# Pacing the GpSimd row gathers of the edge loops against the previous tile's gathers

A Trainium2 kernel in raw Bass, reviewed for correctness before it was run.

## The reference

~~~python
import numpy as np
import jax
import jax.numpy as jnp
def _softmax(x, axis=-1):
    return jax.nn.softmax(x, axis=axis)
def _gelu(x):
    return jax.nn.gelu(x, approximate=True)
def _silu(x):
    return jax.nn.silu(x)
def _sigmoid(x):
    return jax.nn.sigmoid(x)
def _layernorm(x, axis=-1, eps=1e-05):
    m = jnp.mean(x, axis=axis, keepdims=True)
    v = jnp.var(x, axis=axis, keepdims=True)
    return (x - m) / jnp.sqrt(v + eps)
def _scatter_add(tgt, idx, src, axis=0):
    return tgt.at[idx].add(src)
def _segment_sum(src, seg, n):
    return jax.ops.segment_sum(src, seg, n)
kernel_name = 'mk_gnn_resnorm_d2_gnn_r8_67eeed'
def setup_inputs(seed: int=0):
    np.random.seed(seed)
    _w = jnp.asarray
    def _rec_inputs():
        import jax
        import jax.numpy as jnp
        _gk = jax.random.key(seed)
        x = -0.0009044 + 1 * jax.random.normal(jax.random.fold_in(_gk, 1), (12500, 16), jnp.float32)
        _s = jax.random.randint(jax.random.fold_in(_gk, 2), (200000,), 0, 12500, jnp.int32)
        _d = jax.random.randint(jax.random.fold_in(_gk, 3), (200000,), 0, 12500, jnp.int32)
        _loop = jnp.arange(12500, dtype=jnp.int32)
        src = jnp.concatenate([_s, _d, _loop])
        dst = jnp.concatenate([_d, _s, _loop])
        _o = jnp.argsort(dst, stable=True)
        src = src[_o]
        dst = dst[_o]
        edge_attr_8 = -0.00019784 + 0.999804 * jax.random.normal(jax.random.fold_in(_gk, 12), (412500, 8), jnp.float32)
        edge_weight = jax.random.uniform(jax.random.fold_in(_gk, 14), (412500,), jnp.float32, 0.0, 1)
        return (x, src, dst, edge_attr_8, edge_weight)
    x, src, dst, edge_attr_8, edge_weight = _rec_inputs()
    def _L0_gnn_setup():
        import jax, jax.numpy as jnp
        import numpy as np
        N_NODES = 12500
        N_EDGES = 400000
        F_IN = 16
        F_HID = 32
        def _gcn_conv(x, row, col, edge_w, W, b, num_nodes):
            loop = jnp.arange(num_nodes)
            r = jnp.concatenate([row, loop])
            c = jnp.concatenate([col, loop])
            ew = jnp.concatenate([edge_w, jnp.ones((num_nodes,), dtype=edge_w.dtype)])
            deg = jax.ops.segment_sum(ew, c, num_segments=num_nodes)
            dis = jnp.where(deg > 0, jax.lax.rsqrt(deg), 0.0)
            norm = dis[r] * ew * dis[c]
            xw = x @ W.T
            msg = xw[r] * norm[:, None]
            out = jax.ops.segment_sum(msg, c, num_segments=num_nodes)
            return out + b
        key = jax.random.key(seed)
        ks = jax.random.split(key, 8)
        x = jax.random.normal(ks[0], (N_NODES, F_IN), dtype=jnp.float32)
        edge_index = jax.random.randint(ks[1], (2, N_EDGES), 0, N_NODES, dtype=jnp.int64)
        edge_w = jax.random.uniform(ks[2], (N_EDGES,), dtype=jnp.float32)
        W1 = jax.random.normal(ks[3], (F_HID, F_IN), dtype=jnp.float32) * 0.1
        b1 = jax.random.normal(ks[4], (F_HID,), dtype=jnp.float32) * 0.1
        W2 = jax.random.normal(ks[5], (F_IN, F_HID), dtype=jnp.float32) * 0.1
        b2 = jax.random.normal(ks[6], (F_IN,), dtype=jnp.float32) * 0.1
        return {'x': x, 'edge_index': edge_index, 'edge_w': edge_w, 'W1': W1, 'b1': b1, 'W2': W2, 'b2': b2, 'num_nodes': N_NODES}
    _L0_gnn_all = _L0_gnn_setup()
    _L0_gnn_in = {k: v for k, v in _L0_gnn_all.items() if k in ('W1', 'b1', 'W2', 'b2')}
    del _L0_gnn_all
    def _L1_gnn_setup():
        import jax, jax.numpy as jnp
        import numpy as np
        N = 6250
        E = 100000
        S = 2
        D_NODE_IN, D_EDGE_IN, D, H, D_OUT = (16, 8, 64, 64, 16)
        LN_EPS = 1e-05
        def _mlp(x, w0, b0, w1, b1):
            return jax.nn.silu(x @ w0 + b0) @ w1 + b1
        def _ln(x, g, b):
            m = jnp.mean(x, axis=-1, keepdims=True)
            v = jnp.var(x, axis=-1, keepdims=True)
            return (x - m) * jax.lax.rsqrt(v + LN_EPS) * g + b
        key = jax.random.key(seed)
        ks = iter(jax.random.split(key, 40))
        p = lambda shape: jax.random.normal(next(ks), shape, dtype=jnp.float32) * 0.1
        inp = {'node_feat': jax.random.normal(next(ks), (N, D_NODE_IN), dtype=jnp.float32), 'edge_feat': jax.random.normal(next(ks), (E, D_EDGE_IN), dtype=jnp.float32), 'senders': jax.random.randint(next(ks), (E,), 0, N, dtype=jnp.int32), 'receivers': jax.random.randint(next(ks), (E,), 0, N, dtype=jnp.int32), 'node_enc_w0': p((D_NODE_IN, H)), 'node_enc_b0': p((H,)), 'node_enc_w1': p((H, D)), 'node_enc_b1': p((D,)), 'node_enc_g': jnp.ones((D,), jnp.float32), 'node_enc_beta': jnp.zeros((D,), jnp.float32), 'edge_enc_w0': p((D_EDGE_IN, H)), 'edge_enc_b0': p((H,)), 'edge_enc_w1': p((H, D)), 'edge_enc_b1': p((D,)), 'edge_enc_g': jnp.ones((D,), jnp.float32), 'edge_enc_beta': jnp.zeros((D,), jnp.float32), 'edge_blk_w0': p((S, 3 * D, H)), 'edge_blk_b0': p((S, H)), 'edge_blk_w1': p((S, H, D)), 'edge_blk_b1': p((S, D)), 'edge_blk_g': jnp.ones((S, D), jnp.float32), 'edge_blk_beta': jnp.zeros((S, D), jnp.float32), 'node_blk_w0': p((S, 2 * D, H)), 'node_blk_b0': p((S, H)), 'node_blk_w1': p((S, H, D)), 'node_blk_b1': p((S, D)), 'node_blk_g': jnp.ones((S, D), jnp.float32), 'node_blk_beta': jnp.zeros((S, D), jnp.float32), 'dec_w0': p((D, H)), 'dec_b0': p((H,)), 'dec_w1': p((H, D_OUT)), 'dec_b1': p((D_OUT,))}
        return inp
    _L1_gnn_all = _L1_gnn_setup()
    _L1_gnn_in = {k: v for k, v in _L1_gnn_all.items() if k in ('node_enc_w0', 'node_enc_b0', 'node_enc_w1', 'node_enc_b1', 'node_enc_g', 'node_enc_beta', 'edge_enc_w0', 'edge_enc_b0', 'edge_enc_w1', 'edge_enc_b1', 'edge_enc_g', 'edge_enc_beta', 'edge_blk_w0', 'edge_blk_b0', 'edge_blk_w1', 'edge_blk_b1', 'edge_blk_g', 'edge_blk_beta', 'node_blk_w0', 'node_blk_b0', 'node_blk_w1', 'node_blk_b1', 'node_blk_g', 'node_blk_beta', 'dec_w0', 'dec_b0', 'dec_w1', 'dec_b1')}
    del _L1_gnn_all
    return {'x': x, 'src': src, 'dst': dst, 'edge_attr_8': edge_attr_8, 'edge_weight': edge_weight, 'L0_gnn_W1': _L0_gnn_in['W1'], 'L0_gnn_b1': _L0_gnn_in['b1'], 'L0_gnn_W2': _L0_gnn_in['W2'], 'L0_gnn_b2': _L0_gnn_in['b2'], 'L1_gnn_node_enc_w0': _L1_gnn_in['node_enc_w0'], 'L1_gnn_node_enc_b0': _L1_gnn_in['node_enc_b0'], 'L1_gnn_node_enc_w1': _L1_gnn_in['node_enc_w1'], 'L1_gnn_node_enc_b1': _L1_gnn_in['node_enc_b1'], 'L1_gnn_node_enc_g': _L1_gnn_in['node_enc_g'], 'L1_gnn_node_enc_beta': _L1_gnn_in['node_enc_beta'], 'L1_gnn_edge_enc_w0': _L1_gnn_in['edge_enc_w0'], 'L1_gnn_edge_enc_b0': _L1_gnn_in['edge_enc_b0'], 'L1_gnn_edge_enc_w1': _L1_gnn_in['edge_enc_w1'], 'L1_gnn_edge_enc_b1': _L1_gnn_in['edge_enc_b1'], 'L1_gnn_edge_enc_g': _L1_gnn_in['edge_enc_g'], 'L1_gnn_edge_enc_beta': _L1_gnn_in['edge_enc_beta'], 'L1_gnn_edge_blk_w0': _L1_gnn_in['edge_blk_w0'], 'L1_gnn_edge_blk_b0': _L1_gnn_in['edge_blk_b0'], 'L1_gnn_edge_blk_w1': _L1_gnn_in['edge_blk_w1'], 'L1_gnn_edge_blk_b1': _L1_gnn_in['edge_blk_b1'], 'L1_gnn_edge_blk_g': _L1_gnn_in['edge_blk_g'], 'L1_gnn_edge_blk_beta': _L1_gnn_in['edge_blk_beta'], 'L1_gnn_node_blk_w0': _L1_gnn_in['node_blk_w0'], 'L1_gnn_node_blk_b0': _L1_gnn_in['node_blk_b0'], 'L1_gnn_node_blk_w1': _L1_gnn_in['node_blk_w1'], 'L1_gnn_node_blk_b1': _L1_gnn_in['node_blk_b1'], 'L1_gnn_node_blk_g': _L1_gnn_in['node_blk_g'], 'L1_gnn_node_blk_beta': _L1_gnn_in['node_blk_beta'], 'L1_gnn_dec_w0': _L1_gnn_in['dec_w0'], 'L1_gnn_dec_b0': _L1_gnn_in['dec_b0'], 'L1_gnn_dec_w1': _L1_gnn_in['dec_w1'], 'L1_gnn_dec_b1': _L1_gnn_in['dec_b1']}
def reference(x, src, dst, edge_attr_8, edge_weight, L0_gnn_W1, L0_gnn_b1, L0_gnn_W2, L0_gnn_b2, L1_gnn_node_enc_w0, L1_gnn_node_enc_b0, L1_gnn_node_enc_w1, L1_gnn_node_enc_b1, L1_gnn_node_enc_g, L1_gnn_node_enc_beta, L1_gnn_edge_enc_w0, L1_gnn_edge_enc_b0, L1_gnn_edge_enc_w1, L1_gnn_edge_enc_b1, L1_gnn_edge_enc_g, L1_gnn_edge_enc_beta, L1_gnn_edge_blk_w0, L1_gnn_edge_blk_b0, L1_gnn_edge_blk_w1, L1_gnn_edge_blk_b1, L1_gnn_edge_blk_g, L1_gnn_edge_blk_beta, L1_gnn_node_blk_w0, L1_gnn_node_blk_b0, L1_gnn_node_blk_w1, L1_gnn_node_blk_b1, L1_gnn_node_blk_g, L1_gnn_node_blk_beta, L1_gnn_dec_w0, L1_gnn_dec_b0, L1_gnn_dec_w1, L1_gnn_dec_b1):
    import jax
    import jax.numpy as jnp
    def _L0_gnn_ref(x, edge_index, edge_w, W1, b1, W2, b2, num_nodes):
        import jax, jax.numpy as jnp
        import numpy as np
        N_NODES = 12500
        N_EDGES = 400000
        F_IN = 16
        F_HID = 32
        def _gcn_conv(x, row, col, edge_w, W, b, num_nodes):
            loop = jnp.arange(num_nodes)
            r = jnp.concatenate([row, loop])
            c = jnp.concatenate([col, loop])
            ew = jnp.concatenate([edge_w, jnp.ones((num_nodes,), dtype=edge_w.dtype)])
            deg = jax.ops.segment_sum(ew, c, num_segments=num_nodes)
            dis = jnp.where(deg > 0, jax.lax.rsqrt(deg), 0.0)
            norm = dis[r] * ew * dis[c]
            xw = x @ W.T
            msg = xw[r] * norm[:, None]
            out = jax.ops.segment_sum(msg, c, num_segments=num_nodes)
            return out + b
        row, col = (edge_index[0], edge_index[1])
        h = _gcn_conv(x, row, col, edge_w, W1, b1, num_nodes)
        h = jax.nn.relu(h)
        out = _gcn_conv(h, row, col, edge_w, W2, b2, num_nodes)
        return out
    def _L1_gnn_ref(node_feat, edge_feat, senders, receivers, node_enc_w0, node_enc_b0, node_enc_w1, node_enc_b1, node_enc_g, node_enc_beta, edge_enc_w0, edge_enc_b0, edge_enc_w1, edge_enc_b1, edge_enc_g, edge_enc_beta, edge_blk_w0, edge_blk_b0, edge_blk_w1, edge_blk_b1, edge_blk_g, edge_blk_beta, node_blk_w0, node_blk_b0, node_blk_w1, node_blk_b1, node_blk_g, node_blk_beta, dec_w0, dec_b0, dec_w1, dec_b1):
        import jax, jax.numpy as jnp
        import numpy as np
        N = 6250
        E = 100000
        S = 2
        D_NODE_IN, D_EDGE_IN, D, H, D_OUT = (16, 8, 64, 64, 16)
        LN_EPS = 1e-05
        def _mlp(x, w0, b0, w1, b1):
            return jax.nn.silu(x @ w0 + b0) @ w1 + b1
        def _ln(x, g, b):
            m = jnp.mean(x, axis=-1, keepdims=True)
            v = jnp.var(x, axis=-1, keepdims=True)
            return (x - m) * jax.lax.rsqrt(v + LN_EPS) * g + b
        num_nodes = node_feat.shape[0]
        n = _ln(_mlp(node_feat, node_enc_w0, node_enc_b0, node_enc_w1, node_enc_b1), node_enc_g, node_enc_beta)
        e = _ln(_mlp(edge_feat, edge_enc_w0, edge_enc_b0, edge_enc_w1, edge_enc_b1), edge_enc_g, edge_enc_beta)
        for s in range(S):
            ce = jnp.concatenate([e, n[senders], n[receivers]], axis=-1)
            e = e + _ln(_mlp(ce, edge_blk_w0[s], edge_blk_b0[s], edge_blk_w1[s], edge_blk_b1[s]), edge_blk_g[s], edge_blk_beta[s])
            agg = jax.ops.segment_sum(e.astype(jnp.float32), receivers, num_segments=num_nodes)
            cn = jnp.concatenate([n, agg.astype(n.dtype)], axis=-1)
            n = n + _ln(_mlp(cn, node_blk_w0[s], node_blk_b0[s], node_blk_w1[s], node_blk_b1[s]), node_blk_g[s], node_blk_beta[s])
        return _mlp(n, dec_w0, dec_b0, dec_w1, dec_b1)
    edge_index = jnp.stack([src, dst])
    x = _layernorm(x + _L0_gnn_ref(x, edge_index, edge_weight, L0_gnn_W1, L0_gnn_b1, L0_gnn_W2, L0_gnn_b2, 12500), axis=-1)
    x = _layernorm(x + _L1_gnn_ref(x, edge_attr_8, src, dst, L1_gnn_node_enc_w0, L1_gnn_node_enc_b0, L1_gnn_node_enc_w1, L1_gnn_node_enc_b1, L1_gnn_node_enc_g, L1_gnn_node_enc_beta, L1_gnn_edge_enc_w0, L1_gnn_edge_enc_b0, L1_gnn_edge_enc_w1, L1_gnn_edge_enc_b1, L1_gnn_edge_enc_g, L1_gnn_edge_enc_beta, L1_gnn_edge_blk_w0, L1_gnn_edge_blk_b0, L1_gnn_edge_blk_w1, L1_gnn_edge_blk_b1, L1_gnn_edge_blk_g, L1_gnn_edge_blk_beta, L1_gnn_node_blk_w0, L1_gnn_node_blk_b0, L1_gnn_node_blk_w1, L1_gnn_node_blk_b1, L1_gnn_node_blk_g, L1_gnn_node_blk_beta, L1_gnn_dec_w0, L1_gnn_dec_b0, L1_gnn_dec_w1, L1_gnn_dec_b1), axis=-1)
    return x
_drawn_inputs = setup_inputs
def setup_inputs(seed=0):
    import zlib
    import numpy as np
    out = dict(_drawn_inputs(seed))
    spreads = {'L1_gnn_node_enc_g': (1.0, 0.2),
     'L1_gnn_node_enc_beta': (0.0, 0.1),
     'L1_gnn_edge_enc_g': (1.0, 0.2),
     'L1_gnn_edge_enc_beta': (0.0, 0.1),
     'L1_gnn_edge_blk_g': (1.0, 0.2),
     'L1_gnn_edge_blk_beta': (0.0, 0.1),
     'L1_gnn_node_blk_g': (1.0, 0.2),
     'L1_gnn_node_blk_beta': (0.0, 0.1)}
    factors = {'edge_weight': 8.0,
     'L0_gnn_W1': 7.766,
     'L1_gnn_node_blk_b0': 39.916,
     'L1_gnn_node_blk_b1': 27.2}
    for name, (base, spread) in spreads.items():
        noise = np.random.default_rng([zlib.crc32(name.encode()), seed]).standard_normal(out[name].shape)
        drawn = base * np.exp(spread * noise) if base else spread * noise
        out[name] = jnp.asarray(drawn.astype(out[name].dtype))
    for name, factor in factors.items():
        out[name] = (out[name] * factor).astype(out[name].dtype)
    return out
~~~

## The kernel before

This version passed the check below.

Parts that the change does not touch are left out, as marked.

~~~python
import itertools
import concourse.bass as bass
from concourse import mybir
from contextlib import ExitStack
F32, I32, BF16, F16 = mybir.dt.float32, mybir.dt.int32, mybir.dt.bfloat16, mybir.dt.float16
ACT = mybir.ActivationFunctionType
ALU = mybir.AluOpType
AX = mybir.AxisListType
N = 12500
E = 412500
C = 98
NP = 128 * C
G = 8
NIT = 404
NT = NIT * G
NIST = 403
NB = 26
NTP = 128 * NB
NTL = NT - (NB - 1) * 128
TABW = 258
EPS = 1e-5
MAGIC = 1597463007.0
XP = 3
GL, GN = 14, 7
ROUND = 12582912.0
SLOT_TILE = [(s // 2) + 4 * (s % 2) for s in range(G)]
TILE_SLOT = [SLOT_TILE.index(t) for t in range(G)]
# ... lines 28 to 32 left out
class Mark:
    def __init__(self, sem):
        self.sem, self.base = sem, 0
    def __call__(self, n):
        return self.sem, self.base + n
    def passed(self, n):
        self.base += n
def bc(ap, shape):
    return ap.to_broadcast(shape)
def build(nc, a, out):
    ctx = ExitStack()
    with ctx:
        def sbuf(c, name, shape, dt=F32):
            return c.enter_context(nc.sbuf_tensor(name, shape, dt))
        def dram(name, shape, dt=F32):
            return nc.dram_tensor(name, shape, dt, kind="Internal").ap()
        def mark(name):
            return Mark(ctx.enter_context(nc.semaphore(name)))
# ... lines 51 to 69 left out
        pair = [ctx.enter_context(nc.psum_tensor(f"pair{i}", [128, 1024], F32)) for i in range(3)]
        ps = [pair[i // 2][:, 512 * (i % 2):512 * (i % 2) + 512] for i in range(6)]
        psw = ctx.enter_context(nc.psum_tensor("psw", [128, 1024], F32))
# ... lines 73 to 114 left out
        NA = sbuf(ctx, "NA", [128, C, 128])
# ... lines 116 to 118 left out
        def lasts_ahead(F):
            E = {80: 16, 64: 20, 16: 24}[F]
# ... lines 121 to 142 left out
        def tables():
            with ExitStack() as c:
# ... lines 145 to 185 left out
                HIT, CUM, BEST, ROW, TI, GI, ZERO, CN, ES, CHAIN, CAR, TAB, SOLO = range(1, 14)
                P_HIST, P_OFF, P_ROW, P_COL = range(1, 5)
                G_IOTA, G_TRI = 6, 7
# ... lines 189 to 225 left out
                def pool(eng):
                    eng.memset(ident[:, :], 0.0).then_inc(g_id.sem, 1)
                    eng.wait_ge(*g_id(1))
                    eng.affine_select(out=ident[:, :], in_=ident[:, :], compare_op=ALU.not_equal, fill=1.0, base=0,
                                      pattern=[[-1, 128]], channel_multiplier=1).then_inc(g_id.sem, 1)
                    eng.iota(iowi[:, :], pattern=[[1, 128]], base=0, channel_multiplier=0).then_inc(g_made.sem, 1)
                    eng.iota(iopi[:, :], pattern=[[0, 1]], base=0, channel_multiplier=1).then_inc(g_made.sem, 1)
                    eng.iota(iogi[:, :], pattern=[[1, GN]], base=0, channel_multiplier=GN).then_inc(g_made.sem, 1)
                    eng.iota(ioti[:, :], pattern=[[128, NB]], base=0, channel_multiplier=1).then_inc(g_made.sem, 1)
                    eng.iota(ionn[:, :], pattern=[[1, 128]], base=0, channel_multiplier=128).then_inc(g_made.sem, 1)
                    eng.memset(tri[:, :], 1.0).then_inc(g_made.sem, 1)
                    eng.wait_ge(*g_made(G_IOTA))
                    eng.affine_select(out=tri[:, :], in_=tri[:, :], compare_op=ALU.is_gt, fill=0.0, base=0,
                                      pattern=[[1, C]], channel_multiplier=-1).then_inc(g_made.sem, 1)
                    eng.iota(nodei[:, :], pattern=[[1, C]], base=0, channel_multiplier=C)
                def pe(eng):
                    eng.wait_ge(*v_made(HIT))
# ... lines 243 to 339 left out
        def weights():
            with ExitStack() as c:
# ... lines 342 to 344 left out
                DC = 7
# ... lines 346 to 364 left out
                SPLITS = [(e_b1[i], b1t[i], 64, 8) for i in range(3)] + [(n_b1[i], b1t[3 + i], 64, 8) for i in range(3)] + [
# ... lines 366 to 384 left out
                N_SP, N_ACT, N_ZERO = 6 * 3 + 2 * 8, 4 + 2 + 12 + 4 + 4 + 8 + 5 + 12 + 1, 8
                def sp(eng):
# ... lines 387 to 416 left out
                    eng.dma_start(xs_d.rearrange("(p c) f -> p (c f)", p=128),
                                  xs[:, :, :].rearrange("p c f -> p (c f)")).then_inc(d_out.sem, 16)
                    eng.wait_ge(*d_out(16 * (5 + 3 * len(SPLITS))))
                    eng.wait_ge(*d_w(16 * N_SP))
                def act(eng):
# ... lines 422 to 500 left out
                def split(eng, n):
                    _, left, W, times = SPLITS[n]
                    for k in range(3):
                        eng.drain()
                        eng.tensor_copy(third[n][k][:, :].rearrange("o (s f) -> o s f", s=times),
                                        bc(left[:, :].rearrange("o (s f) -> o s f", s=1), [1, times, W])).then_inc(v_third.sem, 1)
                        if k < 2:
                            eng.drain()
                            eng.tensor_tensor(rest[n][k][:, :], left[:, :], third[n][k][:, 0:W], ALU.subtract)
                            left = rest[n][k]
                def row_of(eng, to, node):
                    eng.tensor_scalar(to[:, :], node, 1.0 / GL, -(GL - 1) / (2.0 * GL), ALU.mult, ALU.add)
# ... lines 513 to 551 left out
                        eng.wait_ge(*p_bias(s + 1))
                        eng.drain()
                        eng.tensor_copy(both[s][:, 64:128], ps[4 + s][0:1, 0:64])
                        split(eng, 6 + s)
                    for s in range(2):
                        diagonal(eng, zw[s], w0t[s])
                    degrees(eng, 12, C // DC)
                    eng.drain()
                    eng.tensor_scalar(dg[:, :], dsum[:, :], 1.0, None, ALU.add)
                    eng.drain()
                    eng.tensor_scalar(dis[:, :], dg[:, :], 0.0, None, ALU.is_gt)
                    eng.drain()
                    eng.tensor_scalar(dg[:, :], dg[:, :], 1e-30, None, ALU.max)
                    eng.drain()
                    newton(eng, y[:, :], dg[:, :], nt1[:, :], nt2[:, :])
                    eng.drain()
                    eng.tensor_tensor(dis[:, :], dis[:, :], y[:, :], ALU.mult)
                    eng.wait_ge(*d_x(16))
                    eng.drain()
                    eng.tensor_tensor(xs[:, :, :], xf[:, :, :], bc(dis[:, :].rearrange("p (c o) -> p c o", o=1), [128, C, 16]),
                                      ALU.mult).then_inc(v_xs.sem, 1)
                in_block(nc, {"sync": sp, "scalar": act, "gpsimd": pool, "vector": dve, "tensor": pe})
        weights()
        def drive(eng, step, tail):
            for j in range(11):
                step(j, j // 8, j % 8)
            with eng.Fori(1, (NIST - 3) // 8) as i:
                for b in range(3, 11):
                    step(i * 8 + b, i, b)
            for j in range(NIST, NIST + tail):
                step(j, j // 8, j % 8)
        def turns(k, d):
            return (NIST - k + d - 1) // d
        def stage(j, off):
            return not isinstance(j, int) or 0 <= j - off < NIST
        def done(eng, sem, j, off):
            v = j - (off - 1)
            if not isinstance(v, int) or v > 0:
                eng.wait_ge(sem.sem, v + sem.base)
        def landed(eng, sems, n, i, b, off):
            d = len(sems)
            gen = i * (8 // d) + (b - off) // d
            if not isinstance(gen, int) or gen >= 0:
                m = sems[(b - off) % d]
                eng.wait_ge(m.sem, (gen + 1) * (16 * n) + m.base)
        def halves(eng, m, j, off, n):
            v = (j - off) * 2 + n
            if not isinstance(v, int) or v > 0:
                eng.wait_ge(m.sem, v + m.base)
        def settle(eng, sem):
            eng.sem_inc(sem, 1)
        iow8 = bc(iow[:, :].rearrange("p (o e) -> p o e", o=1), [128, G, 128])
        def onehot(eng, P, columns, j):
            return eng.tensor_tensor(P[:, :, :], bc(columns.rearrange("p (o e) -> p o e", o=1), [128, G, 128]),
                                     bc(dlT[:, bass.ds(j * G, G)].rearrange("p (s o) -> p s o", o=1), [128, G, 128]),
                                     ALU.is_equal)
        L_BW, L_Z, L_PT, L_PRE, L_LN, L_SEG, L_ST, L_SUM = 2, 2, 3, 4, 5, 6, 7, 7
        v_p, p_seg, a_seg, a_h, p_pre, p_x, a_sq, v_ln, v_msg = [
            mark(f"e_{n}") for n in ("vp", "pseg", "aseg", "ah", "ppre", "px", "asq", "vln", "vmsg")]
        v_pt, p_rt, a_rt, v_sum, a_zr = [mark(f"e_{n}") for n in ("vpt", "prt", "art", "vsum", "azr")]
        p_u, v_red, v_tab = [mark(f"e_{n}") for n in ("pu", "vred", "vtab")]
        s_m = [ctx.enter_context(nc.semaphore(f"e_mark{b}")) for b in range(2)]
        v_ix, s_blank = mark("e_vix"), mark("e_blank")
        s_g, s_z, s_so, s_ro, s_dl = [[mark(f"e_{n}{b}") for b in range(m)]
                                      for n, m in (("g", 8), ("z", 8), ("so", 2), ("ro", 4), ("dl", 2))]
        def edge_loop(tag, FG, table, seg_d, mlp=None, attr=False, expand=False, zsrc=None, zw=None, zout=None, ew2=None, counted=None, held=None, xp=0):
            L_GA = 2 if expand else 3
            GA = G - xp
            near = held is not None
            FS = (64 if mlp else 0) + (FG if ew2 is not None else 0)
            FM = FS - FG if ew2 is not None else 64
            SP_ = 128 if FS == 80 else FS
            seg_rows = seg_d.rearrange("w t f -> w (t f)")
            with ExitStack() as c:
                def many(name, shape, dt=F32, n=2):
                    return [sbuf(c, f"{tag}_{name}{b}", shape, dt) for b in range(n)]
                def landings(name, n):
                    return [Mark(c.enter_context(nc.semaphore(f"{tag}_{name}{b}"))) for b in range(n)]
                columns = psw[:, 512:640] if expand else ps[4][:, 0:128]
                L_DONE = L_SUM + 1 if mlp and zout is not None and not attr else L_ST
                ix = many("ix", [128, G], I32, n=8)
                gt = many("gt", [128, G, FG], n=8)
                thin = near and not mlp
                P = many("P", [128, G, 128], BF16 if thin else F32)
                R = many("R", [128, G, FS])
                sg = many("sg", [128, G * FS])
                if mlp:
                    hT, sq = many("hT", [128, 512]), many("sq", [128, G, 64])
                    ss, vv, yy, tt, mq = [sbuf(c, f"{tag}_{n}", [128, G]) for n in ("ss", "vv", "yy", "tt", "mq")]
                    summed = zout is not None and not attr
                    DZ = 8 if summed else 4
                    s_zt = s_z[0:DZ]
# ... lines 644 to 648 left out
                if held is not None:
                    Oh, dl = many("Oh", [128, GN, xp * 128], BF16), many("dl", [128, 2 * xp * 128], F16)
                    part = [sbuf(c, f"{tag}_part{k}", [128, GN, FG, GL], BF16) for k in range(3)]
                    left = sbuf(c, f"{tag}_left", [128, GN, FG, GL])
                    own = sbuf(c, f"{tag}_sel", [128, xp, FG, GL])
                    Rp = many("Rp", [128, G, 3, FG], BF16)
# ... lines 655 to 664 left out
                    settle(eng, s_m[0])
                    _, at = nc.values_load_multi_w_load_instructions(
                        basei[0:1, bass.ds((j - L_BW) * G + first, 4)], engines=[which], min_val=0, max_val=N * 192,
                        skip_runtime_bounds_check_because="a tile's first dst is a node's number")
                    for t in range(4):
                        eng.dma_start(Bw[k][:, first + t, :], tb_f[bass.ds(at[t], 128 * 192)].rearrange("(p f) -> p f", f=192)
                                      ).then_inc(s_bw[k].sem, 16)
                def load_z(eng, j, b):
                    k = (b - L_Z) % DZ
                    if summed:
                        done(eng, v_sum, j, L_Z + DZ)
                    else:
                        done(eng, p_pre, j, L_Z + DZ)
                    settle(eng, s_m[0])
                    src = a["attr_t"] if attr else zsrc
                    eng.dma_start(zt[k][:, :], src[bass.ds(j - L_Z, 1), :, :].rearrange("o p n -> p (o n)")).then_inc(s_z[k].sem, 16)
                def sp(eng):
                    if held is not None:
                        eng.dma_start(seg64_d[:, NT - 96:NT, :], bc(none_d.rearrange("w (o f) -> w o f", o=1), [128, 96, 64])
                                      ).then_inc(s_blank.sem, 16)
                    def step(j, i, b):
                        if stage(j, 0) and expand and b % 2 == 0:
                            h = (b // 2) % 2
                            done(eng, v_pt, j, 3)
                            settle(eng, s_m[0])
                            eng.dma_start(dl[h][:, :], dl_d[bass.ds(j * (G * 128), 2 * G * 128)].partition_broadcast(128)
                                          ).then_inc(s_dl[h].sem, 16)
                        if stage(j, 0) and held is not None and b % 2 == 0:
                            h = (b // 2) % 2
                            done(eng, v_pt, j, 3)
                            settle(eng, s_m[0])
                            eng.dma_start(dl[h][:, :].rearrange("p (o e) -> p o e", o=2),
                                          hp_d[bass.ds(j, 2), (XP - xp) * 128:].partition_broadcast(128)).then_inc(s_dl[h].sem, 16)
                        if stage(j, L_Z) and attr:
                            load_z(eng, j, b)
                        if stage(j, L_BW) and expand:
                            windows(eng, mybir.EngineType.SP, j, b, 0)
                    drive(eng, step, L_BW if expand or attr else 0)
                    if held is not None:
                        eng.wait_ge(*s_blank(16))
                def pool(eng):
                    def step(j, i, b):
                        if stage(j, L_GA):
                            k = (b - L_GA) % 8
                            done(eng, v_ix, j, L_GA)
                            settle(eng, s_m[1])
                            for s in range(GA):
                                eng.indirect_dma_start(out=gt[k][:, s, :], out_offset=None, in_=table[:, :],
                                                       in_offset=bass.IndirectOffsetOnAxis(ap=ix[k][:, s:s + 1], axis=0),
                                                       ).then_inc(s_g[k].sem, 16)
                    drive(eng, step, L_GA)
                    E, early = lasts_ahead(FS)
                    for k in range(2):
                        eng.wait_ge(*s_so[k](16 * (E * 128 // G // 2)))
                    for q in range(E):
                        eng.indirect_dma_start(
                            out=early[:, q, :], out_offset=None, in_=seg_d.rearrange("w t f -> (w t) f"),
                            in_offset=bass.IndirectOffsetOnAxis(ap=lidx[:, q:q + 1], axis=0)).then_inc(s_last[q // 4].sem, 16)
                def dve(eng):
                    eng.tensor_copy(columns, iow[:, :])
                    for k in range(3):
                        eng.tensor_copy(ix[k][:, :], srcT[:, k * G:k * G + G]).then_inc(v_ix.sem, 1)
                    eng.drain()
                    if counted == 0:
                        eng.tensor_tensor(NA[:, :, 64:128], bc(cnt[:, :].rearrange("p (c o) -> p c o", o=1), [128, C, 64]),
                                          bc(e_be[0][:, :].rearrange("p (o f) -> p o f", o=1), [128, C, 64]), ALU.mult)
                    elif counted is not None:
                        for k in range(C):
                            eng.scalar_tensor_tensor(out=NA[:, k, 64:128], in0=e_be[counted][:, :], scalar=cnt[:, k:k + 1],
                                                     in1=NA[:, k, 64:128], op0=ALU.mult, op1=ALU.add)
                    if held is not None:
                        table_parts(eng)
                    def chosen(j, k, k8):
                        done(eng, p_u, j, L_LN)
                        for t in range(xp):
                            last = eng.scalar_tensor_tensor(
                                out=own[:, t, :, :], in0=bc(iow[:, 0:GL].rearrange("p (f l) -> p f l", f=1), [128, FG, GL]),
                                scalar=colT[:, bass.ds((j - L_LN) * XP + XP - xp + t, 1)],
                                in1=near_out(k, t).rearrange("p (f l) -> p f l", l=GL), op0=ALU.is_equal, op1=ALU.mult)
                        last.then_inc(v_red.sem, 1)
                        eng.drain()
                        eng.reduce_sum(gt[k8][:, GA:G, :], own[:, :, :, :], axis=AX.X)
                        eng.drain()
                    def message_parts(eng, k):
                        eng.tensor_copy(Rp[k][:, :, 0, :], R[k][:, :, :])
                        eng.drain()
                        eng.tensor_tensor(rest[:, :, :], R[k][:, :, :], Rp[k][:, :, 0, :], ALU.subtract)
                        eng.drain()
                        eng.tensor_copy(Rp[k][:, :, 1, :], rest[:, :, :])
                        eng.drain()
                        return eng.tensor_tensor(Rp[k][:, :, 2, :], rest[:, :, :], Rp[k][:, :, 1, :], ALU.subtract)
                    def indices(j, b):
                        eng.tensor_copy(ix[(b + 3) % 8][:, :], srcT[:, bass.ds((j + 3) * G, G)]).then_inc(v_ix.sem, 1)
                    def step(j, i, b):
                        if expand and (stage(j, 0) or stage(j, L_PT)):
                            done(eng, p_pre, j, L_PT + 2)
                            if stage(j, 0):
                                indices(j, b)
                        if mlp and summed and stage(j, L_SUM):
                            k, kz = (b - L_SUM) % 4, (b - L_SUM) % DZ
                            done(eng, p_rt, j, L_SUM)
                            landed(eng, s_ro, 1, i, b, L_SUM + 4)
                            eng.scalar_tensor_tensor(out=rT[k][:, :], in0=ps[5][:, :], scalar=gct[1][:, 0:1], in1=zt[kz][:, :],
                                                     op0=ALU.mult, op1=ALU.add).then_inc(v_sum.sem, 1)
                        if stage(j, L_PT) and expand:
                            t = b - L_PT
                            h = (t // 2) % 2
                            eng.wait_ge(s_dl[h].sem, (i * 2 + t // 4 + 1) * 16 + s_dl[h].base)
                            eng.tensor_scalar(Pt[t % 2][:, :], dl[h][:, t % 2 * G * 128:(t % 2 + 1) * G * 128], iop[:, 0:1], None,
                                              ALU.is_equal).then_inc(v_pt.sem, 1)
                        if stage(j, L_PT) and held is not None:
                            t = b - L_PT
                            h = (t // 2) % 2
                            eng.wait_ge(s_dl[h].sem, (i * 2 + t // 4 + 1) * 16 + s_dl[h].base)
                            done(eng, p_u, j, L_PT + 2)
                            for g in range(GN):
                                last = eng.tensor_scalar(Oh[t % 2][:, g, :], dl[h][:, t % 2 * xp * 128:(t % 2 + 1) * xp * 128],
                                                         iog[:, g:g + 1], None, ALU.is_equal)
                            last.then_inc(v_pt.sem, 1)
                        if stage(j, L_LN):
                            k, k8 = (b - L_LN) % 2, (b - L_LN) % 8
                            if held is not None:
                                chosen(j, k, k8)
                            done(eng, p_seg, j, L_LN + 2)
                            if ew2 is not None:
                                landed(eng, s_g, GA, i, b, L_LN)
                                last = eng.tensor_tensor(R[k][:, :, FM:FS], gt[k8][:, :, :],
                                                         bc(ew2[:, bass.ds((j - L_LN) * G, G)].rearrange("p (s o) -> p s o", o=1),
# ... lines 793 to 796 left out
                                last.then_inc(v_msg.sem, 1)
                        if stage(j, 0) and ew2 is not None:
                            indices(j, b)
                        if stage(j, L_LN):
                            k = (b - L_LN) % 2
                            onehot(eng, P[k], columns, j - L_LN).then_inc(v_p.sem, 1)
                            if mlp:
                                done(eng, a_sq, j, L_LN)
                                eng.reduce_sum(ss[:, :], sq[k][:, :, :], axis=AX.X)
# ... lines 806 to 812 left out
                                eng.tensor_tensor(R[k][:, :, 0:64], ps[2 + k][:, :].rearrange("p (s f) -> p s f", s=G),
                                                  bc(yy[:, :].rearrange("p (s o) -> p s o", o=1), [128, G, 64]),
                                                  ALU.mult).then_inc(v_ln.sem, 1)
                    drive(eng, step, L_SUM if mlp and summed else L_LN)
                def table_parts(eng):
                    x = held.rearrange("p (g l) f -> p g f l", l=GL)
                    for n in range(3):
# ... lines 820 to 822 left out
                        if n < 2:
                            for g in range(GN):
                                eng.tensor_tensor(left[:, g, :, :], x[:, g, :, :], part[n][:, g, :, :], ALU.subtract)
                            eng.drain()
                            x = left[:, :, :, :]
                    eng.drain().then_inc(v_tab.sem, 1)
                def act(eng):
                    warm(eng)
                    def step(j, i, b):
                        if stage(j, L_SEG) and attr:
                            done(eng, v_ln, j, L_SEG)
                            done(eng, p_rt, j, L_SEG + 1)
                            eng.activation(zr[:, :, :], R[(b - L_SEG) % 2][:, :, 0:64], ACT.Copy).then_inc(a_zr.sem, 1)
                        if stage(j, L_LN) and mlp:
                            k = (b - L_LN) % 2
                            done(eng, p_x, j, L_LN)
                            done(eng, v_ln, j, L_LN + 2)
                            eng.activation(sq[k][:, :, :].rearrange("p s f -> p (s f)"), ps[2 + k][:, :],
                                           ACT.Square).then_inc(a_sq.sem, 1)
                        if stage(j, L_PRE) and mlp:
                            k = (b - L_PRE) % 2
                            done(eng, p_pre, j, L_PRE)
# ... lines 845 to 847 left out
                            else:
                                eng.activation(hT[k][:, :], ps[k][:, :], ACT.Silu).then_inc(a_h.sem, 1)
                        if stage(j, L_SEG):
                            k = (b - L_SEG) % 2
                            done(eng, p_seg, j, L_SEG)
# ... lines 853 to 856 left out
                            if attr:
                                done(eng, p_rt, j, L_SEG)
                                landed(eng, s_ro, 1, i, b, L_SEG + 4)
                                eng.activation(rT[(b - L_SEG) % 4][:, :], ps[5][:, :], ACT.Copy, scale=gct[0][:, 0:1]).then_inc(a_rt.sem, 1)
                        if stage(j, L_Z) and mlp and not attr:
                            load_z(eng, j, b)
                        if stage(j, L_BW) and expand:
                            windows(eng, mybir.EngineType.Activation, j, b, 4)
                        if stage(j, L_ST):
                            k = (b - L_ST) % 2
                            done(eng, a_seg, j, L_ST)
                            settle(eng, s_m[0])
                            eng.dma_start(seg_rows[:, bass.ds((j - L_ST) * (G * FS), G * FS)], sg[k][:, :]).then_inc(s_so[k].sem, 16)
                        if stage(j, L_DONE) and zout is not None:
                            k = (b - L_DONE) % 4
                            if summed:
# ... lines 873 to 883 left out
                def pe(eng):
                    if held is not None:
                        eng.wait_ge(*v_tab(1))
                    def fetch(j, b):
# ... lines 888 to 890 left out
                        for t in range(xp):
                            for g in range(GN):
                                for n in range(3):
                                    last = eng.matmul(near_out(k, t), Oh[k][:, g, 128 * t:128 * t + 128],
                                                      part[n][:, g, :, :].rearrange("p f l -> p (f l)"),
                                                      start=g == 0 and n == 0 and t % 2 == 0, stop=g == GN - 1 and n == 2,
                                                      skip_group_check=True)
                        last.then_inc(p_u.sem, 1)
                    def step(j, i, b):
                        if stage(j, L_PRE) and held is not None:
                            fetch(j, b)
                        if stage(j, L_LN) and mlp:
                            k = (b - L_LN) % 2
                            done(eng, a_h, j, L_LN)
                            done(eng, v_ln, j, L_LN + 2)
                            for q in range(4):
                                eng.matmul(ps[2 + k][:, 128 * q:128 * q + 128], hT[k][:, 128 * q:128 * q + 128],
                                           mlp[0][:, :], start=q == 0, stop=False, skip_group_check=True)
                            eng.matmul(ps[2 + k][:, :], ones67[32 * mlp[1]:32 * mlp[1] + 3, :], e_b1[mlp[1]], start=False, stop=True,
                                       skip_group_check=True).then_inc(p_x.sem, 1)
                        if stage(j, L_PRE) and mlp:
                            k = (b - L_PRE) % 2
                            done(eng, a_h, j, L_PRE + 2)
                            if expand:
                                landed(eng, s_g, G, i, b, L_PRE)
                                rows = gt[(b - L_PRE) % 8][:, :, :].rearrange("p s f -> p (s f)")
                                for q in range(4):
# ... lines 918 to 926 left out
                            eng.matmul(ps[k][:, :], (e_w0 if attr else zw)[:, :], zt[(b - L_PRE) % DZ][:, :],
                                       start=not expand, stop=True, skip_group_check=True).then_inc(p_pre.sem, 1)
                        if stage(j, L_SEG):
                            k = (b - L_SEG) % 2
                            done(eng, v_p, j, L_SEG)
                            if mlp:
                                done(eng, v_ln, j, L_SEG)
                            if ew2 is not None:
                                done(eng, v_msg, j, L_SEG)
                            done(eng, a_seg, j, L_SEG + 1)
                            for s in range(G):
                                t = SLOT_TILE[s]
                                for n in range(3 if thin else 1):
                                    last = eng.matmul(psw[:, SP_ * t:SP_ * t + FS], P[k][:, s, :], Rp[k][:, s, n, :] if thin else R[k][:, s, :],
                                                      start=n == 0, stop=n == 2 or not thin)
                            last.then_inc(p_seg.sem, 1)
                            if zout is not None:
# ... lines 944 to 955 left out
                progs = {"gpsimd": pool, "vector": dve, "scalar": act, "tensor": pe}
                if mlp or held is not None:
                    progs["sync"] = sp
                in_block(nc, progs)
                for m in (v_p, p_seg, a_seg):
                    m.passed(NIST)
                v_ix.passed(NIST + 3)
                for m in (a_h, p_pre, p_x, a_sq, v_ln) if mlp else ():
                    m.passed(NIST)
                if expand or near:
                    v_pt.passed(NIST)
                for k in range(8):
                    s_g[k].passed(16 * GA * turns(k, 8))
                for k in range(DZ if mlp else 0):
                    s_z[k].passed(16 * turns(k, DZ))
                for k in range(2):
                    s_so[k].passed(16 * turns(k, 2))
                    if expand or near:
                        s_dl[k].passed(16 * ((NIT // 2 - k + 1) // 2))
                for k in range(4 if zout is not None else 0):
                    s_ro[k].passed(16 * turns(k, 4))
                if attr:
                    p_rt.passed(NIST)
                    a_rt.passed(NIST)
                if mlp and summed:
                    p_rt.passed(NIST)
                    v_sum.passed(NIST)
# ... lines 983 to 988 left out
        GROUPS = [(g, min(8, C - g)) for g in range(0, C, 8)]
        N_PART = 5
        LASTS = [(q, min(4, NB - q)) for q in range(0, NB, 4)]
        s_solo, s_first, s_part = [mark(f"s_{n}") for n in ("solo", "first", "part")]
        s_last = [mark(f"s_last{n}") for n in range(len(LASTS))]
        s_sum = [mark(f"s_sum{n}") for n in range(len(GROUPS))]
        p_lt, v_lt, v_scan, p_lb, v_lb = [mark(n) for n in ("p_lt", "v_lt", "v_scan", "p_lb", "v_lb")]
        class Sums:
# ... lines 997 to 1007 left out
            def sp(self, eng):
                Q = NB - 1
# ... lines 1010 to 1012 left out
                done = 0
                for n in range(1, len(LASTS), 2):
                    upto = min(LASTS[n][0] + LASTS[n][1], Q)
                    eng.wait_ge(*v_lb(n + 1))
                    eng.dma_start(self.tiles(done, upto - done), self.first[:, done:upto, :]).then_inc(s_part.sem, 16)
                    done = upto
                eng.wait_ge(*v_lb(len(LASTS)))
                eng.dma_start(self.tiles(done, Q - done), self.first[:, done:Q, :]).then_inc(s_part.sem, 16)
                eng.dma_start(self.seg_d[0, Q * 128:NT, :], self.first[0:NTL, Q, :]).then_inc(s_part.sem, 16)
# ... lines 1022 to 1035 left out
            def pe(self, eng):
                FS = self.FS
# ... lines 1038 to 1052 left out
            def dve(self, eng):
                FS = self.FS
# ... lines 1055 to 1071 left out
            def passed(self):
                n = len(LASTS)
                for m, v in ((s_solo, 16), (s_first, 32), (s_part, 16 * N_PART), (v_scan, 1), (p_lt, n), (v_lt, n), (p_lb, n), (v_lb, n)):
                    m.passed(v)
# ... lines 1076 to 1081 left out
        def rounds(order, behind, go):
            for r in range(len(GROUPS) + max(behind)):
                for s in order:
                    if 0 <= r - behind[s] < len(GROUPS):
                        go(s, r - behind[s])
        def need(eng, m, n):
# ... lines 1088 to 1093 left out
        def norm16(eng, x, t1, st):
# ... lines 1095 to 1108 left out
            return eng.tensor_tensor(x[:, :, :], x[:, :, :], b16(st[2]), ALU.mult)
        edge_loop("g1", 16, xs_d, seg80_d, mlp=(e_w1[0], 0), attr=True, zout=z_d, ew2=ew, counted=0)
        def conv1():
            with ExitStack() as c:
# ... lines 1113 to 1120 left out
                ORDER, BEHIND = (2, 3, 0, 1), (0, 0, 1, 1)
                def quarters(m):
                    return [(h, min(4, m - 4 * h)) for h in range((m + 3) // 4)]
                def sp(eng):
                    sums.sp(eng)
                    eng.wait_ge(*v_y(len(GROUPS)))
                    eng.dma_start(ys_d.rearrange("(p c) f -> p (c f)", p=128), all16(ys)).then_inc(s_ys.sem, 16)
                    eng.wait_ge(*s_ys(16))
# ... lines 1129 to 1158 left out
                def act(eng):
                    warm(eng)
                    def go(s, n):
                        k, (g, m) = n % 2, GROUPS[n]
                        w, W = min(4, m), 128 * len(quarters(m))
                        if s == 1:
                            eng.wait_ge(*p_xt(n + 1))
# ... lines 1166 to 1197 left out
        n_in, n_t, n_x, n_h, n_hid, n_mlp, n_sq, n_ss, n_rr, n_new, n_nt, n_nT, n_u, n_out, n_dec, n_fin, n_end, n_tb = [
            mark(f"n_{n}") for n in ("in", "t", "x", "h", "hid", "mlp", "sq", "ss", "rr", "new", "nt", "nT", "u", "out", "dec", "fin", "end", "tb")]
        n_ab = [mark(f"n_ab{k}") for k in range(2)]
        def node_phase(tag, seg_d, w0, b0, stage_i, edges=None, nxt=None):
            with ExitStack() as c:
                enc, dec = edges is None, nxt is None
                FS = 16 if enc else 64
# ... lines 1205 to 1211 left out
                AB = two("AB", [128, 8, 128]) if not dec else None
                TB = [sbuf(c, f"{tag}_TB{b}", [128, 8, 192], BF16) for b in range(2)] if not dec else None
# ... lines 1214 to 1220 left out
                t1 = agg[:, :, 0:16] if dec else None
                n_groups = len(GROUPS)
                ORDER, BEHIND = (6, 2, 3, 4, 7, 5, 0, 1, 8), (0, 0, 1, 1, 2, 2, 3, 3, 3)
                full = N // C
# ... lines 1225 to 1246 left out
                def pe(eng):
                    sums.pe(eng)
                    def go(s, n):
                        k, (g, m) = n % 2, GROUPS[n]
                        W = 64 * m
# ... lines 1252 to 1265 left out
                        if s == 2:
                            eng.wait_ge(*n_x(n + 1))
                            need(eng, n_hid, n)
                            if enc:
                                for i in range(m // 2):
                                    K = min(64, 16 * m)
# ... lines 1272 to 1315 left out
                def act(eng):
                    warm(eng)
                    def go(s, n):
                        k, (g, m) = n % 2, GROUPS[n]
                        W = 64 * m
# ... lines 1321 to 1459 left out
def kernel(**inputs):
# ... lines 1461 to 1495 left out
    for n, x in arr.items():
        x = _np.ascontiguousarray(x)
        arrays[f"in_{n}"] = x
        args[n] = nc.dram_tensor(f"in_{n}", x.shape, _mybir.dt.from_np(x.dtype), kind="ExternalInput").ap()
    out = nc.dram_tensor("out_0", (N, 16), _mybir.dt.float32, kind="ExternalOutput").ap()
# ... lines 1501 to 1504 left out
~~~

## The change

The edge loops that run an MLP issue eight indirect gathers per trip from the GpSimd queue, into one of eight `gt` buffers. The change adds a helper, `mostly`, that waits until all but a given number of a buffer's gathers have completed. Before issuing a new trip's gathers, GpSimd now waits until seven of the previous trip's eight are in. This keeps the gather queue short while one transfer stays in flight, so that the queue does not run dry.

~~~diff
--- before.py
+++ after.py
@@ -593,8 +593,14 @@
             gen = i * (8 // d) + (b - off) // d
             if not isinstance(gen, int) or gen >= 0:
                 m = sems[(b - off) % d]
                 eng.wait_ge(m.sem, (gen + 1) * (16 * n) + m.base)
+        def mostly(eng, sems, n, left, i, b, off):
+            d = len(sems)
+            gen = i * (8 // d) + (b - off) // d
+            if not isinstance(gen, int) or gen >= 0:
+                m = sems[(b - off) % d]
+                eng.wait_ge(m.sem, gen * (16 * n) + (16 * (n - left) + m.base))
         def halves(eng, m, j, off, n):
             v = (j - off) * 2 + n
             if not isinstance(v, int) or v > 0:
                 eng.wait_ge(m.sem, v + m.base)
@@ -706,8 +712,10 @@
                     def step(j, i, b):
                         if stage(j, L_GA):
                             k = (b - L_GA) % 8
                             done(eng, v_ix, j, L_GA)
+                            if stage(j, L_GA + 1) and mlp:
+                                mostly(eng, s_g, GA, 1, i, b, L_GA + 1)
                             settle(eng, s_m[1])
                             for s in range(GA):
                                 eng.indirect_dma_start(out=gt[k][:, s, :], out_offset=None, in_=table[:, :],
                                                        in_offset=bass.IndirectOffsetOnAxis(ap=ix[k][:, s:s + 1], axis=0),
~~~

## The check

The check is the build for the chip, then a run in the instruction-level simulator with its race detector on. The run must end, and the outputs must be finite and agree with the reference within bounds. The ways it can end:

A. it passes
B. a data race: two accesses to the same memory (SBUF, PSUM or DRAM) that nothing orders, a PSUM bank conflict among them
C. a semaphore race: a wait that different increments can meet, or an increment or clear that is not ordered with a wait and can change what the wait sees
D. deadlock or hang: instructions wait on each other for ever, whether the build finds the cycle, the simulator stops, or the run times out
E. NaN or inf turns up in an output or on the way
F. wrong values: finite, but they differ from the reference by more than the check allows
G. a read of memory that was never written or still holds another tile's data, or an access out of bounds
H. the build refuses the kernel: no space, an operand or instruction that the hardware rules do not allow, or a check of the builder such as low-precision accumulation
I. the chip stops the program with an error

## The review, before the run

**Trip arithmetic.** In g1, `L_GA` is 3, so step j issues gather set j-3 and the new wait looks at set j-4. At j=3 `stage(j, L_GA + 1)` is false, so the first set is unpaced. At j=4, `(b - off) % 8` is 0 and `gen` is 0. In the loop, b=3 gives b-off = -1, hence buffer 7 and gen i-1, which is right for set 8i-1. In the tail, j=403 to 405 looks at sets 399 to 401, all issued. With `L_GA` = 2 the same holds one trip earlier. Safe.

**Counts.** Loops with `mlp` that use `landed(eng, s_g, G, ...)` need GA = G = 8, and g1 has xp=0. One generation of `s_g[k]` therefore adds 8 × 16 = 128. The new threshold is 128·gen + 112 + base; the old consumers wait for 128·(gen+1) + base. The base advances by `16 * GA * turns(k, 8)`, which is unchanged because no increment was added. Safe.

**Deadlock.** GpSimd waits only on gathers it issued itself in an earlier step. Their `ix` was written under `done(eng, v_ix, j, L_GA)`, and they need nothing further from GpSimd. The threshold is below the total that will arrive. No cycle.

**Data.** Readers of `gt` keep their full wait: `landed(eng, s_g, GA, i, b, L_LN)` on VectorE, and the G form on TensorE for expand. Nothing reads a buffer on the strength of the new wait. Reuse of `gt[k]` is still ordered through `v_ix` as before. No new SBUF, PSUM or DRAM access, no dtype or layout change, no numerics.

**Build.** The wait value is one multiply and one add on the loop variable, the same form as `landed`. One more computed wait per unrolled step on GpSimd is little beside what ScalarE and VectorE already carry.

**Semaphore meaning: the place that deserves the least trust.** This is `eng.wait_ge(m.sem, gen * (16 * n) + (16 * (n - left) + m.base))` with n=8 and left=1. All eight gathers on `s_g[k]` are issued back to back by `for s in range(GA)`, with no wait between them. Each does `.then_inc(s_g[k].sem, 16)`. The value 112 can be reached by any seven of the eight, or by partial increments from all eight, since each DMA posts its 16 from separate engines.

The Trainium skill's DMA page says that two DMAs on one queue are not ordered in completion. It also says an intermediate value of a shared semaphore does not tell which bytes landed, and it advises one semaphore per in-flight slot. The wait is therefore met by different increments in different legal orders.

The old full wait has no such ambiguity: at 128·(gen+1) every increment so far is included, and the next generation cannot yet have been issued. The rest of the visible code fits that discipline. `s_z`, `s_so` and `s_ro` rotate one semaphore per slot. `s_last[q // 4]` gives each group of GpSimd gathers its own semaphore rather than a running count on one. The new line is the only visible wait that falls inside a batch of concurrent DMA increments.

That the wait is only a throttle does not help with a detector that judges the wait itself: it cannot name the seven gathers the waiter is ordered after. The first chance is early, in g1 at j=4, on `s_g[0]` at 112. The counterargument is that the simulator may treat DMAs of one GpSimd queue as completing in order. Then seven means the first seven, and the version passes.

Chances: A 0.27, B 0.03, C 0.63, D 0.03, E 0.005, F 0.01, G 0.005, H 0.015, I 0.005.

Forecast: C.

## The result

The version failed with a semaphore race.

~~~text
SemaphoreRace: Pool (I-1160) waits for semaphore $153 e_g0 >= 112, which can be met by Pool (I-1136) (incremented it to 16), Pool (I-1139) (incremented it to 32), Pool (I-1142) (incremented it to 48), Pool (I-1145) (incremented it to 64), Pool (I-1148) (incremented it to 80), Pool (I-1151) (incremented it to 96), Pool (I-1154) (incremented it to 112) and also by Pool (I-1139) (incremented it to 32), Pool (I-1142) (incremented it to 48), Pool (I-1145) (incremented it to 64), Pool (I-1148) (incremented it to 80), Pool (I-1151) (incremented it to 96), Pool (I-1154) (incremented it to 112), Pool (I-1157) (incremented it to 128): on hardware the wait may pass after either.
~~~

## The repair

A later version passed the same check. Against the failing version:

~~~diff
--- before.py
+++ after.py
@@ -588,24 +588,18 @@
             v = j - (off - 1)
             if not isinstance(v, int) or v > 0:
                 eng.wait_ge(sem.sem, v + sem.base)
         def landed(eng, sems, n, i, b, off):
             d = len(sems)
             gen = i * (8 // d) + (b - off) // d
             if not isinstance(gen, int) or gen >= 0:
                 m = sems[(b - off) % d]
                 eng.wait_ge(m.sem, (gen + 1) * (16 * n) + m.base)
-        def mostly(eng, sems, n, left, i, b, off):
-            d = len(sems)
-            gen = i * (8 // d) + (b - off) // d
-            if not isinstance(gen, int) or gen >= 0:
-                m = sems[(b - off) % d]
-                eng.wait_ge(m.sem, gen * (16 * n) + (16 * (n - left) + m.base))
         def halves(eng, m, j, off, n):
             v = (j - off) * 2 + n
             if not isinstance(v, int) or v > 0:
                 eng.wait_ge(m.sem, v + m.base)
         def settle(eng, sem):
             eng.sem_inc(sem, 1)
         iow8 = bc(iow[:, :].rearrange("p (o e) -> p o e", o=1), [128, G, 128])
         def onehot(eng, P, columns, j):
             return eng.tensor_tensor(P[:, :, :], bc(columns.rearrange("p (o e) -> p o e", o=1), [128, G, 128]),
@@ -708,19 +702,19 @@
                     drive(eng, step, L_BW if expand or attr else 0)
                     if held is not None:
                         eng.wait_ge(*s_blank(16))
                 def pool(eng):
                     def step(j, i, b):
                         if stage(j, L_GA):
                             k = (b - L_GA) % 8
                             done(eng, v_ix, j, L_GA)
                             if stage(j, L_GA + 1) and mlp:
-                                mostly(eng, s_g, GA, 1, i, b, L_GA + 1)
+                                landed(eng, s_g, GA, i, b, L_GA + 1)
                             settle(eng, s_m[1])
                             for s in range(GA):
                                 eng.indirect_dma_start(out=gt[k][:, s, :], out_offset=None, in_=table[:, :],
                                                        in_offset=bass.IndirectOffsetOnAxis(ap=ix[k][:, s:s + 1], axis=0),
                                                        ).then_inc(s_g[k].sem, 16)
                     drive(eng, step, L_GA)
                     E, early = lasts_ahead(FS)
                     for k in range(2):
                         eng.wait_ge(*s_so[k](16 * (E * 128 // G // 2)))
~~~

## Which parts matter

Each of these was run through the same check:

- only the part of the repair at lines 717 to 717 (from `mostly(eng, s_g, GA, 1, i, b, L_GA + 1)`) of the failing version: passed the check

## Why

**The fault.** The new wait asks for a count that lies inside a batch of gathers that are all in flight on one semaphore. GpSimd issues a trip's gathers in `for s in range(GA):`, with no wait between them. Each one ends in `.then_inc(s_g[k].sem, 16)`. With GA = 8 a full batch adds 8 × 16 = 128.

The helper `mostly` waits for `gen * (16 * n) + (16 * (n - left) + m.base)`. With n = 8 and left = 1 that is 128·gen + 112 + base. So the wait asks for seven of the eight completions and does not say which seven.

**The message, counted out.** The reported wait is `e_g0 >= 112`, so gen and base are both 0. The first printed call is `edge_loop("g1", ...)`, where `L_GA` is 3.

1. At j = 3, k is 0 and GpSimd issues eight gathers on `s_g[0]`. `stage(j, L_GA + 1)` is false, so there is no paced wait. These fit the eight Pool instructions from I-1136 to I-1157.
2. At j = 4, `(b - off) % 8` is 0 and gen is 0. The wait I-1160 is for 112, and all eight gathers may still be in flight.
3. If they complete in issue order, I-1136 to I-1154 raise the count to 112 and the wait passes before I-1157.
4. If the first is late, the other seven, I-1139 to I-1157, supply the same 112 and the wait passes without I-1136.

These are the two sets in the report. After the wait, GpSimd cannot know which seven gathers it follows. The Trainium skill's DMA page says that completion order is not given by the queue, and that an intermediate value of a shared semaphore does not tell which bytes have landed. The report names only whole increments of 16. The page's finer case, shares of 16 from every DMA mixed together, is not what the tool printed.

**The repair.** One line removes the fault: `mostly(eng, s_g, GA, 1, i, b, L_GA + 1)` becomes `landed(eng, s_g, GA, i, b, L_GA + 1)`. That line alone was run and passed.

`landed` waits for 128·(gen + 1) + base. All eight increments of that batch, and of every earlier one on the semaphore, are needed to reach it. The next batch on the same `s_g[k]` comes eight trips later from GpSimd itself, after this wait, so no other increment can meet it. This wait adds no cycle, because it is for gathers that GpSimd itself issued in an earlier step.

Removing the definition of `mostly` has no part in the cure, since after the call is changed nothing printed uses it.

This is a cure and not a silencing: the wait now has one meaning. It gives up the aim of keeping one gather in flight, because each paced trip waits until the previous batch is all in. A version that keeps that aim could put the last gather of each batch on a second semaphore of that buffer and wait for the full count of the other seven, 112·(gen + 1) + base. The readers of `gt` could then wait on both semaphores. Not run.

**Not settled.** One report is shown, and it comes from the first paced wait, so nothing is shown of the later `mlp` loops in the failing version; they call the same line. What either form of pacing does to speed is not shown.

## On a chip

In the printed code the mixed count would do no harm to data: the wait only paces GpSimd, and readers of `gt` keep their own full wait, such as `landed(eng, s_g, GA, i, b, L_LN)`. By the Trainium skill's DMA page the ambiguity is real on hardware, since concurrent DMAs on one semaphore can reach 112 in different ways, so the wait might pass with an early gather unfinished. This rests on the code and that page; no chip run is shown.

## The review in hindsight

The review was right, down to the place: it named "in g1 at j=4, on `s_g[0]` at 112". The deciding step was to ask which increments could make up 112, after noting that the eight gathers are issued back to back with the same `.then_inc(s_g[k].sem, 16)`. It did not stop at the fact that the wait is only a throttle and that every reader of `gt` still has its full wait; it saw that a check of the wait itself does not look at what the wait protects.

The doubt it left open, that DMAs of one GpSimd queue might count as completing in order, is answered by the report: the second set leaves out the first gather, I-1136. The review also offered partial increments from all eight as a second way to 112. The report shows only whole increments, so that part is neither confirmed nor needed.

## What to carry to other kernels

When several DMAs in flight share a semaphore, wait only for a total that exactly one set of the increments can reach, such as here that of the whole batch. A count of "all but one" can be met by different subsets, even when the DMAs come from one queue in program order. This holds for waits that only pace an engine as well: check the wait itself and not just the data behind it. For each new threshold, list the increments that can be outstanding and ask whether exactly one set of them reaches the value.
